# Moving the last two batches' layer-norm roots from ScalarE to GpSimd and rescheduling their routing, ranking and placing into the expert tile loop

A Trainium2 kernel in raw Bass, reviewed for correctness before it was run.

## The reference

~~~python
import numpy as np
import jax
import jax.numpy as jnp
def _softmax(x, axis=-1):
    return jax.nn.softmax(x, axis=axis)
def _gelu(x):
    return jax.nn.gelu(x, approximate=True)
def _silu(x):
    return jax.nn.silu(x)
def _sigmoid(x):
    return jax.nn.sigmoid(x)
def _layernorm(x, axis=-1, eps=1e-05):
    m = jnp.mean(x, axis=axis, keepdims=True)
    v = jnp.var(x, axis=axis, keepdims=True)
    return (x - m) / jnp.sqrt(v + eps)
def _scatter_add(tgt, idx, src, axis=0):
    return tgt.at[idx].add(src)
def _segment_sum(src, seg, n):
    return jax.ops.segment_sum(src, seg, n)
kernel_name = 'mk_seq_postln_d1_jaxref_r8_6c5482'
def setup_inputs(seed: int=0):
    np.random.seed(seed)
    _w = jnp.asarray
    def _L0_attn_setup():
        import jax, jax.numpy as jnp
        import numpy as np
        B, T, C, R = (8, 128, 128, 64)
        EPS = 1e-05
        key = jax.random.key(seed)
        ks = jax.random.split(key, 8)
        x = jax.random.normal(ks[0], (B, T, C), dtype=jnp.float32)
        W_attn = jax.random.normal(ks[1], (3 * C, C), dtype=jnp.float32) * 0.02
        W_proj = jax.random.normal(ks[2], (C, C), dtype=jnp.float32) * 0.02
        lora_attn_A = jax.random.normal(ks[3], (C, R), dtype=jnp.float32) * 0.02
        lora_attn_B = jax.random.normal(ks[4], (R, 3 * C), dtype=jnp.float32) * 0.02
        lora_proj_A = jax.random.normal(ks[5], (C, R), dtype=jnp.float32) * 0.02
        lora_proj_B = jax.random.normal(ks[6], (R, C), dtype=jnp.float32) * 0.02
        bn_gamma = jnp.ones((3 * C,), dtype=jnp.float32)
        bn_beta = jnp.zeros((3 * C,), dtype=jnp.float32)
        return {'x': x, 'W_attn': W_attn, 'W_proj': W_proj, 'lora_attn_A': lora_attn_A, 'lora_attn_B': lora_attn_B, 'lora_proj_A': lora_proj_A, 'lora_proj_B': lora_proj_B, 'bn_gamma': bn_gamma, 'bn_beta': bn_beta}
    _L0_attn_in = _L0_attn_setup()
    def _L0_ffn_setup():
        import jax, jax.numpy as jnp
        import numpy as np
        B, S, D, E, H, K = (4, 256, 128, 8, 512, 2)
        EPS = 1e-06
        def _ln(x, scale, bias):
            m = jnp.mean(x, axis=-1, keepdims=True)
            v = jnp.mean(jnp.square(x - m), axis=-1, keepdims=True)
            return (x - m) * jax.lax.rsqrt(v + EPS) * scale + bias
        key = jax.random.key(seed)
        ks = jax.random.split(key, 4)
        s1 = 1.0 / np.sqrt(D)
        s2 = 1.0 / np.sqrt(H)
        return {'x': jax.random.normal(ks[0], (B, S, D), jnp.float32), 'router_ln_scale': jnp.ones((D,), jnp.float32), 'router_ln_bias': jnp.zeros((D,), jnp.float32), 'router_w': jax.random.normal(ks[1], (E, D), jnp.float32) * s1, 'router_b': jnp.zeros((E,), jnp.float32), 'expert_ln_scale': jnp.ones((E, D), jnp.float32), 'expert_ln_bias': jnp.zeros((E, D), jnp.float32), 'w1': jax.random.normal(ks[2], (E, H, D), jnp.float32) * s1, 'b1': jnp.zeros((E, H), jnp.float32), 'w2': jax.random.normal(ks[3], (E, D, H), jnp.float32) * s2, 'b2': jnp.zeros((E, D), jnp.float32)}
    _L0_ffn_in = _L0_ffn_setup()
    _d = {'L0_attn_x': _L0_attn_in['x'], 'L0_attn_W_attn': _L0_attn_in['W_attn'], 'L0_attn_W_proj': _L0_attn_in['W_proj'], 'L0_attn_lora_attn_A': _L0_attn_in['lora_attn_A'], 'L0_attn_lora_attn_B': _L0_attn_in['lora_attn_B'], 'L0_attn_lora_proj_A': _L0_attn_in['lora_proj_A'], 'L0_attn_lora_proj_B': _L0_attn_in['lora_proj_B'], 'L0_attn_bn_gamma': _L0_attn_in['bn_gamma'], 'L0_attn_bn_beta': _L0_attn_in['bn_beta'], 'L0_ffn_router_ln_scale': _L0_ffn_in['router_ln_scale'], 'L0_ffn_router_ln_bias': _L0_ffn_in['router_ln_bias'], 'L0_ffn_router_w': _L0_ffn_in['router_w'], 'L0_ffn_router_b': _L0_ffn_in['router_b'], 'L0_ffn_expert_ln_scale': _L0_ffn_in['expert_ln_scale'], 'L0_ffn_expert_ln_bias': _L0_ffn_in['expert_ln_bias'], 'L0_ffn_w1': _L0_ffn_in['w1'], 'L0_ffn_b1': _L0_ffn_in['b1'], 'L0_ffn_w2': _L0_ffn_in['w2'], 'L0_ffn_b2': _L0_ffn_in['b2']}
    _x0 = _d['L0_attn_x']
    _d['L0_attn_x'] = jax.random.normal(jax.random.fold_in(jax.random.key(seed), 1), (32, 256, 128), dtype=_x0.dtype)
    del _x0
    return _d
def reference(L0_attn_x, L0_attn_W_attn, L0_attn_W_proj, L0_attn_lora_attn_A, L0_attn_lora_attn_B, L0_attn_lora_proj_A, L0_attn_lora_proj_B, L0_attn_bn_gamma, L0_attn_bn_beta, L0_ffn_router_ln_scale, L0_ffn_router_ln_bias, L0_ffn_router_w, L0_ffn_router_b, L0_ffn_expert_ln_scale, L0_ffn_expert_ln_bias, L0_ffn_w1, L0_ffn_b1, L0_ffn_w2, L0_ffn_b2):
    def _L0_attn_ref(x, W_attn, W_proj, lora_attn_A, lora_attn_B, lora_proj_A, lora_proj_B, bn_gamma, bn_beta):
        import jax, jax.numpy as jnp
        import numpy as np
        B, T, C, R = (8, 128, 128, 64)
        EPS = 1e-05
        Bb, Tt, Cc = x.shape
        Wm_attn = W_attn + (lora_attn_A @ lora_attn_B).reshape(W_attn.shape)
        xa = jnp.einsum('btc,dc->btd', x, Wm_attn)
        mean = xa.mean(axis=(0, 1))
        var = xa.var(axis=(0, 1))
        xa = (xa - mean) * jax.lax.rsqrt(var + EPS) * bn_gamma + bn_beta
        q, k, v = jnp.split(xa, 3, axis=-1)
        scale = 1.0 / jnp.sqrt(jnp.asarray(Cc, dtype=x.dtype))
        att = jnp.einsum('btc,bsc->bts', q, k) * scale
        causal = jnp.tril(jnp.ones((Tt, Tt), dtype=bool))
        att = jnp.where(causal[None, :, :], att, -jnp.inf)
        att = jax.nn.softmax(att, axis=-1)
        y = jnp.einsum('bts,bsc->btc', att, v)
        y = jnp.einsum('btc,dc->btd', y, W_proj)
        Wm_proj = W_proj + (lora_proj_A @ lora_proj_B).reshape(W_proj.shape)
        y = jnp.einsum('btc,dc->btd', y, Wm_proj)
        return y
    def _L0_ffn_ref(x, router_ln_scale, router_ln_bias, router_w, router_b, expert_ln_scale, expert_ln_bias, w1, b1, w2, b2):
        import jax, jax.numpy as jnp
        import numpy as np
        B, S, D, E, H, K = (4, 256, 128, 8, 512, 2)
        EPS = 1e-06
        def _ln(x, scale, bias):
            m = jnp.mean(x, axis=-1, keepdims=True)
            v = jnp.mean(jnp.square(x - m), axis=-1, keepdims=True)
            return (x - m) * jax.lax.rsqrt(v + EPS) * scale + bias
        orig_shape = x.shape
        xf = x.reshape(-1, D)
        T = xf.shape[0]
        logits = _ln(xf, router_ln_scale, router_ln_bias) @ router_w.T + router_b
        probs = jax.nn.softmax(logits, axis=-1)
        topw, topi = jax.lax.top_k(probs, K)
        topw = topw / jnp.sum(topw, axis=-1, keepdims=True)
        gates = jnp.zeros((T, E), xf.dtype).at[jnp.arange(T)[:, None], topi].set(topw)
        def expert(ls, lb, W1, B1, W2, B2):
            h = jax.nn.gelu(_ln(xf, ls, lb) @ W1.T + B1, approximate=False)
            return h @ W2.T + B2
        ys = jax.vmap(expert)(expert_ln_scale, expert_ln_bias, w1, b1, w2, b2)
        out = jnp.einsum('te,etd->td', gates, ys)
        return out.reshape(orig_shape)
    x = L0_attn_x
    x = _layernorm(x + _L0_attn_ref(x, L0_attn_W_attn, L0_attn_W_proj, L0_attn_lora_attn_A, L0_attn_lora_attn_B, L0_attn_lora_proj_A, L0_attn_lora_proj_B, L0_attn_bn_gamma, L0_attn_bn_beta), axis=-1)
    x = _layernorm(x + _L0_ffn_ref(x, L0_ffn_router_ln_scale, L0_ffn_router_ln_bias, L0_ffn_router_w, L0_ffn_router_b, L0_ffn_expert_ln_scale, L0_ffn_expert_ln_bias, L0_ffn_w1, L0_ffn_b1, L0_ffn_w2, L0_ffn_b2), axis=-1)
    return x
_drawn_inputs = setup_inputs
def setup_inputs(seed=0):
    import zlib
    import numpy as np
    out = dict(_drawn_inputs(seed))
    spreads = {'L0_attn_bn_gamma': (1.0, 0.6),
     'L0_attn_bn_beta': (0.0, 0.1),
     'L0_ffn_router_ln_scale': (1.0, 0.2),
     'L0_ffn_router_ln_bias': (0.0, 0.1),
     'L0_ffn_router_b': (0.0, 0.1),
     'L0_ffn_expert_ln_scale': (1.0, 0.2),
     'L0_ffn_expert_ln_bias': (0.0, 0.1),
     'L0_ffn_b1': (0.0, 0.1),
     'L0_ffn_b2': (0.0, 0.1)}
    factors = {'L0_attn_lora_attn_A': 3.675,
     'L0_attn_lora_attn_B': 2.988,
     'L0_attn_lora_proj_A': 4.241,
     'L0_attn_lora_proj_B': 4.139}
    for name, (base, spread) in spreads.items():
        noise = np.random.default_rng([zlib.crc32(name.encode()), seed]).standard_normal(out[name].shape)
        drawn = base * np.exp(spread * noise) if base else spread * noise
        out[name] = jnp.asarray(drawn.astype(out[name].dtype))
    for name, factor in factors.items():
        out[name] = (out[name] * factor).astype(out[name].dtype)
    return out
~~~

## The kernel before

This version passed the check below.

Parts that the change does not touch are left out, as marked.

~~~python
import math
from contextlib import ExitStack
import concourse.bass as bass
from concourse import mybir
F32 = mybir.dt.float32
BF16 = mybir.dt.bfloat16
F16 = mybir.dt.float16
I32 = mybir.dt.int32
U32 = mybir.dt.uint32
ALU = mybir.AluOpType
ACT = mybir.ActivationFunctionType
AXX = mybir.AxisListType.X
P = 128
MASKED = -1e30
EPS_BN = 1e-5
EPS_POST = 1e-5
EPS_FFN = 1e-6
class Progress:
    def __init__(self, eng, sem):
        self.eng, self.sem, self.base, self.n = eng, sem, 0, 0
    def did(self, ins):
        ins.then_inc(self.sem, 1)
        self.n += 1
    def settle(self, at=None):
        self.eng.wait_ge(self.sem, self.base + (self.n if at is None else at))
def wait(eng, sem, value):
    if isinstance(value, int) and value <= 0:
        return
    eng.wait_ge(sem, value)
def run_steps(eng, step, total, unroll, front, back, progress=None, per_loop=0):
    loops = (total - front - back) // unroll
    for k in range(front):
# ... lines 33 to 46 left out
def build(nc, x, x_t, wide, low, r_b, w1_t, b1_rows, w2_t, b2, out):
    NB, T, C = x.shape
    _, E, H = w1_t.shape
    R = low.shape[0]
    HC = H // P
    NTOK = NB * T
    NT = NTOK // P
    TPB = T // P
    CAP = NTOK + P
    DUMMY = E * CAP
# ... lines 57 to 59 left out
    NTILE = 2 * N1
    N_UP = NTILE0 + 2 * (E - 1)
    PARTS = (E + 1, 2 * E + 1)
    NPART = PARTS[1]
# ... lines 64 to 66 left out
    XW = TOK + 1
    W1 = XW - DATA
    VW = E + P
    W2 = 2 * P + 3
    G2, SQ0, TOK2 = 2 * P, 2 * P + 1, 2 * P + 2
    TRASH = DUMMY + E * P
    queue1 = nc.dram_tensor("queue1", [DUMMY + E * P, W1], F32, kind="Internal").ap()
    queue2 = nc.dram_tensor("queue2", [TRASH + 2 * E * P, W2], F32, kind="Internal").ap()
    with ExitStack() as ctx:
        def sb(name, shape, dt=F32):
            return ctx.enter_context(nc.sbuf_tensor(name, shape, dt))
        def sem(name):
            return ctx.enter_context(nc.semaphore(name))
        bank = [ctx.enter_context(nc.psum_tensor(f"bank{i}", [P, 512], F32)) for i in range(8)]
# ... lines 81 to 113 left out
        N_SMALL, N_WARM = 3, 7
# ... lines 115 to 117 left out
        CH = 4
        NCH = NT // CH
# ... lines 120 to 122 left out
        XT_B = 4
# ... lines 124 to 146 left out
        MSQ, SCALE, MEAN_Y, SQ, SHIFT = range(5)
# ... lines 148 to 155 left out
        MT = sb("MT", [P, P])
# ... lines 157 to 177 left out
        U = 4
# ... lines 179 to 186 left out
        SCAT = 16 * TPB
# ... lines 188 to 191 left out
        ohr = sb("ohr", [P, TPB, 2, E])
        (s_z, s_v, s_zs, s_vs, s_sc, s_mx, s_p, s_pt, s_pts, s_y, s_oh, s_rk, s_pos, s_mv6, s_ln, s_rr, s_ge,
         s_yr) = [sem(n) for n in (
            "s_z", "s_v", "s_zs", "s_vs", "s_sc", "s_mx", "s_p", "s_pt", "s_pts", "s_y", "s_oh", "s_rk",
            "s_pos", "s_mv6", "s_ln", "s_rr", "s_ge", "s_yr")]
        s_scat = [sem("s_scat0"), sem("s_scat1")]
        n0_h = sb("n0_h", [P, 2 * E], F16)
        n0 = sb("n0", [P, 2, E])
        base = sb("base", [P, 2, 2, NPART])
        FULL, UP, ALL = range(3)
# ... lines 202 to 212 left out
        picked = sb("picked", [P, 2, 2, 2, NPART])
        tab_p = sb("tab_p", [P, 2, 2, 2])
        tab = sb("tab", [1, 2, NTILE], I32)
        tab_row, tab_e = tab[:, 0, :], tab[:, 1, :]
        ends_i = sb("ends_i", [1, 2 * E], I32)
        gd = sb("gd", [P, NT])
        e_col = sb("e_col", [P, TPB])
        s_n0, s_tot, s_tabp, s_tabt, s_tab, s_pad, s_zero, s_n0t = [sem(n) for n in (
            "s_n0", "s_tot", "s_tabp", "s_tabt", "s_tab", "s_pad", "s_zero", "s_n0t")]
        s_rows, s_pad2 = [sem(n) for n in ("s_rows", "s_pad2")]
        PROLOGUE, EARLY = 3, (1, 2)
        FOLD_AT = 6
        LIST_AT, LIST_STEPS, TAKE_AT = 8, 12, 22
        PE_STEP_AT_TILE = {2: NB + 2, 4: NB + 3}
        DVE_STEP_AT_TILE = {1: NB + 2, 3: NB + 3}
        COUNT0 = NB0 + 3
        LATE_GE = 2
        CARRY_AHEAD = 2
        s_padd = sem("s_padd")
        XR, WR = 16, 4
        xg = sb("xg", [P, XR, W2])
        xg_int = xg[:].bitcast(I32)
        xgT = late([P, 2, P])
        w1c = late([P, WR, H])
        hs = late([P, 2, HC, P])
        orow = late([P, XR, W2])
        orow_int = orow.bitcast(I32)
        yt = sb("yt", [P, 2, P])
        zt = sb("zt", [P, 4, P])
        st_z, mv_z = sb("st_z", [P, 4, 6]), sb("mv_z", [P, 4, 2])
        ve_z, r_z = sb("ve_z", [P, 4]), sb("r_z", [P, 4])
        neg_half = sb("neg_half", [P, 3])
        eps_0, eps_1 = sb("eps_0", [P, 1]), sb("eps_1", [P, 1])
        s_xg = [sem(f"s_xg{i}") for i in range(XR)]
        s_yo = [sem(f"s_yo{i}") for i in range(XR)]
        s_xn, s_gm, s_ac = sem("s_xn"), sem("s_gm"), sem("s_ac")
        s_ve, s_pw, s_on = sem("s_ve"), sem("s_pw"), sem("s_on")
        s_gt, s_gts, s_w1s, s_h, s_hs, s_yy, s_ys = [sem(n) for n in (
            "s_gt", "s_gts", "s_w1s", "s_h", "s_hs", "s_yy", "s_ys")]
        BY_SP, BY_ACT = 3, 3
        s_w1d = [sem(f"s_w1d{i}") for i in range(BY_SP)]
        ln_z = sb("ln_z", [P, 4])
        s_ra = sem("s_ra")
        s_own_pool = sem("s_own_pool")
        def own_wait(eng, s_own):
            eng.sem_inc(s_own, 1)
        zero_col = sb("zero_col", [P, 1])
        def x_row(b, t):
            return x_all[:, b * TPB + t, DATA:DATA + P]
        def x_cols(b, t, first, end):
            return x_all[:, b * TPB + t, first:end]
        def of_batch(b):
            return slice(b * TPB, (b + 1) * TPB)
        block = ctx.enter_context(nc.Block())
        @block.sync
        def _(sp):
            def load_chunk(c):
                sp.dma_start(x_all[:, c * CH:(c + 1) * CH, DATA:DATA + P], x_chunks[c]).then_inc(s_x[c], 16)
            def load_columns(c):
                here = slice(c * XT_B * T, (c + 1) * XT_B * T)
# ... lines 273 to 287 left out
            def pad(e, second):
                n = E + e if second else e
                end = sp.value_load(ends_i[0:1, n:n + 1], min_val=e * CAP, max_val=e * CAP + NTOK)
                rows = (pad2_rows if second else pad_rows)[:, e, :]
                sp.dma_start((queue2 if second else queue1)[bass.ds(end, P), :], rows).then_inc(s_padd, 16)
            def load_rows(j):
                slot = j % XR
# ... lines 295 to 328 left out
            sp.wait_ge(s_padd, 16 * 2 * E)
            for j in range(N1 + NTILE0, NTILE):
                load_rows(j)
            rows_written(NTILE)
        @block.gpsimd
        def _(pool):
            pg = Progress(pool, s_pool)
            pool.memset(warm[:], 0.0).then_inc(s_warm, 1)
            pool.memset(x_all[:, :, MEAN:MEAN + 1], 1.0).then_inc(s_one, 1)
            pg.did(pool.memset(ones[:], 1.0))
            pg.did(pool.memset(ones_b[:], 1.0))
# ... lines 340 to 350 left out
            for g in range(2):
                last = PARTS[g] - 1
                pg.did(pool.iota(look[:, g, 0, 1, 0:last], [[0, g + 1], [1, E]], base=0, channel_multiplier=0,
                                 allow_small_or_imprecise_dtypes=True))
                pg.did(pool.iota(look[:, g, 1, 1, 0:last], [[0, g + 1], [1, E]], base=0, channel_multiplier=0,
                                 allow_small_or_imprecise_dtypes=True))
                pg.did(pool.memset(look[:, g, :, 1, last:last + 1], E - 1.0))
                pg.did(pool.memset(base[:, g, :, last:last + 1], float(DUMMY)))
                pg.did(pool.memset(start[:, g, :, 0:1], float(g * NTILE0)))
            pg.did(pool.memset(neg_half[:], -0.5))
            pg.did(pool.iota(x_int[:, :, TOK], [[P, NT]], base=0, channel_multiplier=1))
            pg.did(pool.memset(e_col[:], math.e))
            pg.did(pool.memset(eps_0[:], EPS_POST))
            pg.did(pool.memset(eps_1[:], EPS_POST * EPS_FFN))
            pg.did(pool.iota(j_iota[:], [[NTILE0, 2]], base=0, channel_multiplier=1, allow_small_or_imprecise_dtypes=True))
            pg.did(pool.iota(part[:], [[0, 1]], base=0, channel_multiplier=1, allow_small_or_imprecise_dtypes=True))
            for c in range(2):
                pg.did(pool.iota(base[:, 0, c, 0:E], [[CAP, E]], base=0, channel_multiplier=0,
                                 allow_small_or_imprecise_dtypes=True))
            pg.settle()
            pg.did(pool.affine_select(out=ident[:], in_=ones[:], pattern=[[-1, P]], compare_op=ALU.is_equal,
                                      fill=0.0, base=0, channel_multiplier=1))
            pg.did(pool.affine_select(out=mask[:, 0:P], in_=mask[:, 0:P], pattern=[[-1, P]], compare_op=ALU.is_ge,
                                      fill=MASKED, base=0, channel_multiplier=1))
            for n in range(3):
# ... lines 376 to 386 left out
                                 base=TRASH + first, channel_multiplier=1))
                pg.did(pool.iota(pad2_rows[:].bitcast(I32)[:, :, TOK2:TOK2 + 1], [[P, E], [0, 1]],
                                 base=NTOK + first, channel_multiplier=1))
                pg.settle()
            pg.did(pool.memset(pad_rows[:], 0.0))
            pg.did(pool.memset(pad2_rows[:], 0.0))
            pg.settle()
            pg.did(pool.memset(pad_rows[:, :, ROOT0 - DATA:ROOT0 - DATA + 1], 1.0))
            pg.did(pool.memset(pad2_rows[:, :, SQ0:SQ0 + 1], 1.0))
            number_pads(0)
            pool.sem_inc(s_rows, 1)
            pool.wait_ge(s_var, 1)
            pool.tensor_tensor(rstd[:], bn[:, MSQ, :], neg_half[:], ALU.pow).then_inc(s_rstd, 1)
            def second_pads():
                pool.wait_ge(s_zero, 32)
                number_pads(E * P)
                pool.sem_inc(s_pad2, 1)
            def part_transfers():
                pg.settle()
                pg.did(pool.memset(idle[:, 0:3, :], 0.0))
            def gate(b):
                here = of_batch(b)
                pool.wait_ge(s_oh, b + 1)
                pg.did(pool.tensor_tensor(x_all[:, here, GE], e_col[:], gd[:, here], ALU.pow))
            def scatter(b):
                if b < NB - LATE_GE:
                    pool.wait_ge(s_ge, b + 1)
                else:
                    gate(b)
                pool.wait_ge(s_pos, b + 1)
                for t in range(TPB):
                    part_transfers()
                    own_wait(pool, s_own_pool)
                    pool.indirect_dma_start(
                        out=queue1, out_offset=bass.IndirectOffsetOnAxis(x_int[:, b * TPB + t, POS1:POS1 + 1], 0),
                        in_=x_all[:, b * TPB + t, DATA:DATA + W1], in_offset=None).then_inc(s_scat[b >= NB0], 16)
            carried = {}
            def carry(j):
                slot = j % XR
                pool.wait_ge(s_gm, j + 1)
                sd = xg[:, slot, ROOT0 - DATA:ROOT0 - DATA + 1]
                pg.did(pool.tensor_tensor(orow[:, slot, SQ0:SQ0 + 1], sd, sd, ALU.mult))
                pg.did(pool.tensor_copy(orow_int[:, slot, TOK2:TOK2 + 1],
# ... lines 430 to 440 left out
            def root(j):
                pool.wait_ge(s_ve, j - N1 + 1)
                at = slice(j % 4, j % 4 + 1)
                pool.tensor_tensor(r_z[:, at], ve_z[:, at], neg_half[:, 0:1], ALU.pow).then_inc(s_pw, 1)
            def send_out(j):
                slot = j % XR
                pool.wait_ge(s_on, j - N1 + 1)
                own_wait(pool, s_own_pool)
                pool.indirect_dma_start(
                    out=out, out_offset=bass.IndirectOffsetOnAxis(xg_int[:, slot, TOK2:TOK2 + 1], 0),
                    in_=orow[:, slot, 0:P], in_offset=None).then_inc(s_yo[slot], 16)
            def first_pass(j):
                if j + CARRY_AHEAD < N1:
                    carry(j + CARRY_AHEAD)
                send_on(j)
            BETWEEN = 3
            for b in range(NB):
                scatter(b)
                if b == NB0:
                    second_pads()
                if b == NB - BETWEEN:
                    for j in range(CARRY_AHEAD):
                        carry(j)
                if b >= NB - BETWEEN:
                    first_pass(b - (NB - BETWEEN))
            for j in range(BETWEEN, N1):
                first_pass(j)
            for j in range(N1, NTILE):
                if j < NTILE - BY_ACT:
                    root(j)
                if j > N1:
                    send_out(j - 1)
            send_out(NTILE - 1)
        s_fold_pe, s_fold_dve = sem("s_fold_pe"), sem("s_fold_dve")
        @block.tensor
        def _(pe):
# ... lines 477 to 481 left out
            def fold_round(r):
                wait(pe, s_fold_dve, r)
                if r == 0:
# ... lines 485 to 487 left out
                    last = mm(bank[2][:, 0:P], pB, pAT, start=True, stop=True)
                else:
                    pe.wait_ge(s_const, 1)
                    mm(bank[2][:, P:2 * P], wp, wpmT[:], start=True, stop=True)
# ... lines 492 to 498 left out
            ROUND_AFTER_CHUNK = {4: 0, 9: 1}
            def fold_w1(e):
                pe.wait_ge(s_w1[e // 3], 16 * len(range(E)[e // 3 * 3:e // 3 * 3 + 3]))
                if e == 0:
                    pe.wait_ge(s_fl, 1)
                    pe.wait_ge(s_b1s, 1)
                wait(pe, s_wc, e if e > W1_FIRST else e - W1_FIRST + 1)
                mm(fold_bank(e)[:], fold_l[:, e, :], w1r[:, e], start=True, stop=False)
                mm(fold_bank(e)[:], pick_b[:, e, :], b1s[:], start=False, stop=True).then_inc(s_wt, 1)
# ... lines 508 to 571 left out
            def attend(b):
# ... lines 573 to 579 left out
                mm(bank[5][:, VW:2 * VW], prT[:, s, 1, :], v1, start=False, stop=True).then_inc(s_y, 1)
            def rank(b):
                pe.wait_ge(s_oh, b + 1)
                wait(pe, s_pos, b)
# ... lines 584 to 590 left out
            def first_steps():
# ... lines 592 to 614 left out
                make_v(3)
            def attend_step(k, q, use, known):
                has = {d: 0 <= k - d < NB for d in (-1, 1, 4)}
                ahead = k + 1
# ... lines 619 to 628 left out
                if has[-1]:
                    make_v(ahead)
                    scores(ahead, ahead % 2)
                if has[1]:
                    attend(k - 1)
                if W1_FIRST <= k - FOLD_AT + W1_FIRST < E:
                    fold_w1(k - FOLD_AT + W1_FIRST)
                if known == COUNT0:
                    pe.wait_ge(s_wc, E)
                    pe.wait_ge(s_n0, 1)
                    mm(bank[6][:, 0:2 * E], ones_h[:], n0_h[:], start=True, stop=True).then_inc(s_n0t, 1)
                if known == COUNT0 + 7:
                    spread_table(0)
            def spread_table(g):
# ... lines 643 to 650 left out
            for k in range(PROLOGUE, NB):
                attend_step(k, k % U, k // U, k)
            def ffn_step(k, q, use, known):
                if known is None or known >= 2:
                    e = pe.value_load(tab_e[0:1, bass.ds(k - 2, 1)], min_val=0, max_val=E - 1)
                if known is None or known < NTILE:
                    slot = k % XR
                    if k < N1:
                        pe.wait_ge(s_xn, k + 1)
                    else:
                        pe.wait_ge(s_xg[slot], k // XR * 16 + 16)
                    wait(pe, s_gts, k - 1)
                    tr(bank[q % 2][:, 0:P], (orow if k < N1 else xg)[:, slot, 0:P], ident[:]).then_inc(s_gt, 1)
                if known is None or 0 <= known - 1 < NTILE:
                    j, s = k - 1, (q - 1) % 2
                    pe.wait_ge(s_gts, j + 1)
                    if j < BY_SP:
                        pe.wait_ge(s_w1d[j], 16)
                    else:
                        pe.wait_ge(s_w1s, j - BY_SP + 1)
                    wait(pe, s_hs, j - 1)
                    for h in range(HC):
                        last = mm(bank[2 + s][:, h * P:(h + 1) * P], w1c[:, (q - 1) % WR, h * P:(h + 1) * P],
                                  xgT[:, s, :], start=True, stop=True)
                    last.then_inc(s_h, 1)
                if known in PE_STEP_AT_TILE:
                    step = PE_STEP_AT_TILE[known]
                    attend_step(step, step % U, 0, step)
                if known is None or 0 <= known - 2 < NTILE:
                    j, s = k - 2, q % 2
                    if j == 0:
                        keep_warm(3)
                    pe.wait_ge(s_hs, j + 1)
                    wait(pe, s_ys, j - 1)
                    if known == 3:
                        pe.wait_ge(s_yr, NB)
                    for h in range(HC):
                        last = mm(bank[4 + s][:, 0:P], hs[:, s, h, :],
                                  w2T[:, bass.ds(e, 1), h, :].rearrange("p a d -> p (a d)"),
                                  start=(h == 0), stop=(h == HC - 1))
                    last.then_inc(s_yy, 1)
                if known == 7:
                    pe.wait_ge(s_pos, NB)
                    count_batch(NB - 1).then_inc(s_tot, 1)
                if known == TAKE_AT - 2:
                    spread_table(1)
                if known is not None and known + 1 == NTILE0:
                    pe.wait_ge(s_tab, 2)
            def last_steps():
                rank(NB - 4)
                turn_p(NB - 1)
                pe.wait_ge(s_zs, NB)
                ffn_step(0, 0, 0, 0)
                attend(NB - 1)
                pe.wait_ge(s_vs, NB)
                ffn_step(1, 1, 0, 1)
                rank(NB - 3)
            def keep_warm(n):
                for _ in range(n):
                    mm(bank[6][:, 0:P], warm[:], warm[:], start=True, stop=True)
            last_steps()
            pe.wait_ge(s_tab, 1)
            keep_warm(8)
            pe.wait_ge(s_w2, 16 * E)
            for k in range(2, NTILE + 2):
                ffn_step(k, k % (2 * WR), k // (2 * WR), k)
        @block.scalar
        def _(act):
            def cp(out_, in_, bias=0.0):
                return act.activation(out_, in_, ACT.Identity, bias=bias)
            act.dma_start(low_s[:], low).then_inc(s_small, 16)
            act.dma_start(wide_s[:], wide).then_inc(s_small, 16)
            act.dma_start(rb[:], r_b.unsqueeze(0)).then_inc(s_small, 16)
            act.preload_act_table_set("natural_log_exp_and_others")
            act.wait_ge(s_x[4], 16)
            act.dma_start(b1f[:], b1_rows).then_inc(s_b1f, 16)
# ... lines 727 to 742 left out
            def copy_v(b):
                act.wait_ge(s_v, b + 1)
                wait(act, s_y, b - U + 1)
                from_x = bank[1][:, 0:2 * (E + VW)].rearrange("p (t c) -> p t c", t=TPB)
                cp(x_all[:, of_batch(b), 0:E], from_x[:, :, 0:E])
                cp(vs[:, b % U], from_x[:, :, E:E + VW]).then_inc(s_vs, 1)
            def roots(b, gated=None):
                s = b % 2
                act.wait_ge(s_mv6, b + 1)
                var = x_all[:, of_batch(b), ROOT]
                act.activation(lnv[:, s, :, 1], var, ACT.Ln, bias=eps_0[:])
                act.activation(lnv[:, s, :, 0], var, ACT.Ln, bias=eps_1[:],
                               scale=1.0 + EPS_FFN).then_inc(s_ln, 1)
                if gated is not None:
                    gate(gated)
                act.wait_ge(s_ln, b + 1)
                act.activation(x_all[:, of_batch(b), ROOT:ROOT0 + 1], lnv[:, s], ACT.Exp, scale=-0.5).then_inc(s_rr, 1)
            def copy_p(b):
                act.wait_ge(s_pt, b + 1)
# ... lines 762 to 772 left out
            def first_steps():
# ... lines 774 to 780 left out
                copy_v(1)
                roots(0)
                copy_p(1)
                copy_z(3)
                exponentials(2)
                copy_v(2)
                copy_v(3)
            def attend_step(k):
                has = {d: 0 <= k - d < NB for d in (-1, 0, 1, 2, 4)}
                if has[-1]:
                    copy_z(k + 1)
                if has[1]:
                    copy_p(k - 1)
                if has[-1]:
                    copy_v(k + 1)
                if W1_FIRST <= k - 1 - FOLD_AT + W1_FIRST < E:
                    copy_w1(k - 1 - FOLD_AT + W1_FIRST)
                if has[0]:
                    exponentials(k)
                if has[2]:
                    roots(k - 2, k - 4 if has[4] else None)
            def gate(b):
                act.wait_ge(s_oh, b + 1)
                act.activation(x_all[:, of_batch(b), GE], gd[:, of_batch(b)], ACT.Exp).then_inc(s_ge, 1)
            first_steps()
            for k in range(PROLOGUE, NB):
                attend_step(k)
            AHEAD = 2
            assert AHEAD + 1 == BY_SP
            def fetch_w1(k, q):
                e = act.value_load(tab_e[0:1, bass.ds(k, 1)], min_val=0, max_val=E - 1)
                wait(act, s_h, k - WR + 1)
                cp(w1c[:, q % WR, :], w1T[:, bass.ds(e, 1), :].rearrange("p a h -> p (a h)"),
                   bias=zero_col[:]).then_inc(s_w1s, 1)
            def copy_turned(k, q):
                act.wait_ge(s_gt, k + 1)
                wait(act, s_h, k - 1)
                cp(xgT[:, q % 2, :], bank[q % 2][:, 0:P], bias=one_col[:]).then_inc(s_gts, 1)
            def last_steps():
                copy_p(NB - 1)
                copy_turned(0, 0)
                roots(NB - 2)
                gate(NB - 4)
                copy_turned(1, 1)
                roots(NB - 1)
                gate(NB - 3)
                act.wait_ge(s_tab, 1)
            def ffn_step(k, q, use, known):
                if 2 <= k < NTILE:
                    copy_turned(k, q)
                if 1 <= k < NTILE - AHEAD:
                    fetch_w1(k + AHEAD, q + AHEAD)
                if known is None or 0 <= known - 1 < NTILE:
                    j, s = k - 1, (q - 1) % 2
                    act.wait_ge(s_h, j + 1)
                    wait(act, s_yy, j - 1)
                    act.activation(hs[:, s].rearrange("p h t -> p (h t)"), bank[2 + s][:], ACT.Gelu).then_inc(s_hs, 1)
            last_steps()
            act.preload_act_table_set("gelu_and_others")
            def root(j):
                n = j - (NTILE - BY_ACT)
                at = slice(j % 4, j % 4 + 1)
                act.wait_ge(s_ve, j - N1 + 1)
                act.activation(ln_z[:, at], ve_z[:, at], ACT.Ln, bias=zero_col[:]).then_inc(s_ln, 1)
                act.wait_ge(s_ln, NB + n + 1)
                act.activation(r_z[:, at], ln_z[:, at], ACT.Exp, scale=-0.5).then_inc(s_ra, 1)
            LOOP = 2 * WR
            for k in range(NTILE + 1):
                if k + AHEAD == NTILE0:
                    act.wait_ge(s_tab, 2)
                ffn_step(k, k % LOOP, k // LOOP, k)
            act.preload_act_table_set("natural_log_exp_and_others")
            for j in range(NTILE - BY_ACT, NTILE):
                root(j)
        @block.vector
        def _(v):
# ... lines 857 to 860 left out
            def fold_round(r):
                v.wait_ge(s_fold_pe, r + 1)
                if r == 0:
# ... lines 864 to 866 left out
                    op(v.tensor_tensor(wpmT[:], bank[2][:, 0:P], wpT, ALU.add))
                else:
                    op(v.tensor_copy(wp2T[:, E:VW], bank[2][:, P:2 * P]))
                    op(v.tensor_copy(wp2[:], bank[2][:, 2 * P:3 * P]))
# ... lines 871 to 911 left out
            pg.settle()
            v.tensor_tensor(bn[:, MSQ, :], bn[:, MSQ, :], bn[:, SQ, :], ALU.subtract).then_inc(s_var, 1)
            v.wait_ge(s_wr, 1)
            op(v.tensor_copy(wp2T[:, 0:E], bank[2][:, 3 * P + 2 * E:3 * P + 3 * E]))
            v.wait_ge(s_rstd, 1)
            op(v.tensor_tensor(bn[:, SCALE, :], rstd[:], gb[:, 0, :], ALU.mult))
            pg.settle()
# ... lines 919 to 943 left out
            def split_constant(n):
                op(v.tensor_copy(cvp[:, n, :], cv[:]))
                pg.settle()
                op(v.tensor_copy(cv3[32 * n:32 * n + 1, :].rearrange("p (t c) -> p t c", t=TPB)[:, :, E:E + VW],
                                 cvp[32 * n:32 * n + 1, n, :].unsqueeze(1).to_broadcast([1, TPB, VW])))
                if n < 2:
                    op(v.tensor_tensor(cv[:], cv[:], cvp[:, n, :], ALU.subtract))
# ... lines 951 to 953 left out
            def one_hots(b):
                return oh_all[:, of_batch(b), :, :]
            def row_max(b):
                s = b % 2
# ... lines 958 to 966 left out
            def residual(b):
# ... lines 968 to 973 left out
                last.then_inc(s_yr, 1)
                v.wait_ge(s_yr, b + 1)
                for t in range(TPB):
                    op(v.bn_stats(st6[:, t, :], x_row(b, t)))
                pg.settle()
                for t in range(TPB):
                    last = v.bn_aggr(x_cols(b, t, MEAN, MEAN + 2), st6[:, t, :])
                last.then_inc(s_mv6, 1)
            def logits(b, t):
                op(v.scalar_tensor_tensor(out=lg[:, t, :], in0=x_cols(b, t, 0, E), scalar=x_cols(b, t, ROOT, ROOT + 1),
                                          in1=r_bias[:], op0=ALU.mult, op1=ALU.add))
            def route(b):
                v.wait_ge(s_rr, b + 1)
                for t in range(TPB):
                    logits(b, t)
                pg.settle()
                for t in range(TPB):
                    op(v.max(mx8[:, t, :], lg[:, t, :]))
                pg.settle()
                op(v.tensor_tensor(gd[:, of_batch(b)], mx8[:, :, 1], mx8[:, :, 0], ALU.subtract))
                for t in range(TPB):
                    op(v.max_index(ix8[:, t, :], mx8[:, t, :], lg[:, t, :]))
                pg.settle()
                v.tensor_tensor(one_hots(b), iota_e[:].unsqueeze(1).unsqueeze(1).to_broadcast([P, TPB, 2, E]),
                                ix8[:, :, 0:2].unsqueeze(3).to_broadcast([P, TPB, 2, E]),
                                ALU.is_equal).then_inc(s_oh, 1)
            def place(b):
                v.wait_ge(s_rk, b + 1)
                op(v.tensor_tensor(ohr[:], one_hots(b), rkb, ALU.mult))
                pg.settle()
                with nc.allow_low_precision(reason="whole numbers below 2**24"):
                    v.tensor_reduce(x_int[:, of_batch(b), POS1:POS2 + 1], ohr[:], AXX, ALU.add).then_inc(s_pos, 1)
            def first_steps():
                row_max(0)
                for n in range(1, 3):
                    split_constant(n)
                v.sem_inc(s_cv, 1)
                row_max(1)
                invert(0)
                residual(0)
                row_max(2)
                invert(1)
                route(0)
                place(0)
            def attend_step(k, q, use, known):
                has = {d: 0 <= k - d < NB for d in (0, 1, 2, 3, 4)}
                has[3] = has[3] and k - 3 > EARLY[-1]
                has[4] = has[4] and k - 4 > EARLY[-1]
                if known >= COUNT0:
                    list_first_group(2 * (known - COUNT0))
                b2, s2, b3, s3, b4 = k - 2, k % 2, k - 3, (k - 3) % 2, k - 4
                if known == COUNT0 + 9:
                    take_table(0)
                if has[0]:
                    row_max(k)
                if has[2]:
                    v.wait_ge(s_y, b2 + 1)
                    pg.settle()
                    for t in range(TPB):
# ... lines 1033 to 1035 left out
                    last.then_inc(s_yr, 1)
                if has[3]:
                    v.wait_ge(s_rr, b3 + 1)
                    for t in range(TPB):
                        logits(b3, t)
                    made_lg = pg.n
                if has[2]:
                    v.wait_ge(s_yr, b2 + 1)
                    for t in range(TPB):
                        op(v.bn_stats(st6[:, t, :], x_row(b2, t)))
                    made_st = pg.n
                if has[3]:
                    pg.settle(made_lg)
                    for t in range(TPB):
                        op(v.max(mx8[:, t, :], lg[:, t, :]))
                    made_mx = pg.n
                if has[2]:
                    pg.settle(made_st)
                    for t in range(TPB):
                        last = v.bn_aggr(x_cols(b2, t, MEAN, MEAN + 2), st6[:, t, :])
                    last.then_inc(s_mv6, 1)
                if has[3]:
                    pg.settle(made_mx)
                    op(v.tensor_tensor(gd[:, of_batch(b3)], mx8[:, :, 1], mx8[:, :, 0], ALU.subtract))
                    for t in range(TPB):
                        op(v.max_index(ix8[:, t, :], mx8[:, t, :], lg[:, t, :]))
                    made_ix = pg.n
                if has[4]:
                    v.wait_ge(s_rk, b4 + 1)
                    op(v.tensor_tensor(ohr[:], one_hots(b4), rkb, ALU.mult))
# ... lines 1066 to 1071 left out
                if has[4]:
                    pg.settle(made_ohr)
                    with nc.allow_low_precision(reason="whole numbers below 2**24"):
                        v.tensor_reduce(x_int[:, of_batch(b4), POS1:POS2 + 1], ohr[:], AXX, ALU.add).then_inc(s_pos, 1)
                if has[1]:
                    invert(k - 1)
# ... lines 1078 to 1083 left out
            N_TILES = (NTILE0, N1 - NTILE0)
# ... lines 1085 to 1155 left out
            PARTS_OF_TABLE = (spread_parts, compare_parts, count_parts, pick_part, take_part, sum_part, finish_table)
# ... lines 1157 to 1188 left out
            LAST = 3
# ... lines 1190 to 1194 left out
            def normalise(j):
                slot = j % XR
                v.wait_ge(s_xg[slot], j // XR * 16 + 16)
                v.tensor_scalar(orow[:, slot, 0:P], xg[:, slot, 0:P], xg[:, slot, MEAN - DATA:MEAN - DATA + 1],
                                xg[:, slot, ROOT - DATA:ROOT - DATA + 1], ALU.subtract, ALU.mult).then_inc(s_xn, 1)
            def column(j, c):
                return xg[:, j % XR, c - DATA:c - DATA + 1]
# ... lines 1202 to 1227 left out
            def variance(j):
                pg.settle()
                v.scalar_tensor_tensor(out=ve_z[:, j % 4:j % 4 + 1], in0=xg[:, j % XR, SQ0:SQ0 + 1], scalar=EPS_POST,
                                       in1=mv_z[:, j % 4, 1:2], op0=ALU.mult, op1=ALU.add).then_inc(s_ve, 1)
            def finish(j):
                if j < NTILE - BY_ACT:
                    v.wait_ge(s_pw, j - N1 + 1)
                else:
                    v.wait_ge(s_ra, j - (NTILE - BY_ACT) + 1)
                v.tensor_scalar(orow[:, j % XR, 0:P], zt[:, j % 4, :], mv_z[:, j % 4, 0:1], r_z[:, j % 4:j % 4 + 1],
                                ALU.subtract, ALU.mult).then_inc(s_on, 1)
            def ffn_step(k):
                ahead, j = k + 1, k - LAST
                if ahead < N1:
                    if ahead > 2:
                        normalise(ahead)
                    gate_sum(ahead)
                if 0 <= j < NTILE:
                    add_bias(j)
                if ahead < N1:
# ... lines 1248 to 1250 left out
                if 0 <= j < N1:
                    first_result(j)
                if N1 <= j < NTILE:
                    total(j)
                if N1 <= j - 1:
# ... lines 1256 to 1261 left out
                    variance(j - 1)
            for j in range(2):
                normalise(j)
                attend_step(NB + j, (NB + j) % U, 0, NB + j)
            normalise(2)
            for j in range(2):
                gate_sum(j)
                gate_invert(j)
                gate_second(j)
            v.wait_ge(s_go, 16)
            for k in range(1, NTILE + LAST + 1):
                ffn_step(k)
                if k in DVE_STEP_AT_TILE:
                    step = DVE_STEP_AT_TILE[k]
                    attend_step(step, step % U, 0, step)
                list_second_group(k - LIST_AT)
                if k == TAKE_AT:
                    take_table(1)
            finish(NTILE - 1)
NAMES = ("x", "W_attn", "W_proj", "lora_attn_A", "lora_attn_B", "lora_proj_A", "lora_proj_B", "bn_gamma", "bn_beta")
FFN_NAMES = ("router_ln_scale", "router_ln_bias", "router_w", "router_b", "expert_ln_scale", "expert_ln_bias",
             "w1", "b1", "w2", "b2")
def kernel(**inputs):
    import numpy as np
    import concourse.bacc as bacc
    from concourse.bass_utils import run_bass_kernel_spmd
    nc = bacc.Bacc("TRN2", target_bir_lowering=False, num_devices=1)
# ... lines 1289 to 1312 left out
    for name, a in laid.items():
        arrays[name] = np.ascontiguousarray(a)
        args.append(nc.dram_tensor(name, a.shape, mybir.dt.from_np(a.dtype), kind="ExternalInput").ap())
    shape = inputs["L0_attn_x"].shape
    n_tok = shape[0] * shape[1]
    out = nc.dram_tensor("out", [n_tok + 2 * n_exp * P, width], F32, kind="ExternalOutput").ap()
# ... lines 1319 to 1322 left out
~~~

## The change

The change clears ScalarE's path from attention into the expert tiles. The roots of the last two batches are computed on GpSimd with `pow` in `late_roots`, and the gates of two more batches move there too (`LATE_GE = 4`). ScalarE can then load the Gelu table before `last_steps` and reach the first tile sooner. Routing, ranking and placing of those two batches become explicit entries at chosen tiles. The second table's listing moves four tiles later to match, and a warm-up run of matmuls is dropped.

~~~diff
--- before.py
+++ after.py
@@ -221,13 +221,17 @@
             "s_n0", "s_tot", "s_tabp", "s_tabt", "s_tab", "s_pad", "s_zero", "s_n0t")]
         s_rows, s_pad2 = [sem(n) for n in ("s_rows", "s_pad2")]
         PROLOGUE, EARLY = 3, (1, 2)
         FOLD_AT = 6
-        LIST_AT, LIST_STEPS, TAKE_AT = 8, 12, 22
-        PE_STEP_AT_TILE = {2: NB + 2, 4: NB + 3}
-        DVE_STEP_AT_TILE = {1: NB + 2, 3: NB + 3}
+        LIST_AT, LIST_STEPS, TAKE_AT = 12, 12, 26
+        LATE_ROOTS = 2
+        ROOTS_BEFORE = {NB - 6: NB - 2, NB - 5: NB - 1}
+        RANK_AT_TILE = {6: NB - 2, 8: NB - 1}
+        ROUTE_AT_TILE = {4: NB - 2, 6: NB - 1}
+        PLACE_AT_TILE = {7: NB - 2, 9: NB - 1}
+        COUNT_AT = 11
         COUNT0 = NB0 + 3
-        LATE_GE = 2
+        LATE_GE = 4
         CARRY_AHEAD = 2
         s_padd = sem("s_padd")
         XR, WR = 16, 4
         xg = sb("xg", [P, XR, W2])
@@ -240,9 +244,11 @@
         yt = sb("yt", [P, 2, P])
         zt = sb("zt", [P, 4, P])
         st_z, mv_z = sb("st_z", [P, 4, 6]), sb("mv_z", [P, 4, 2])
         ve_z, r_z = sb("ve_z", [P, 4]), sb("r_z", [P, 4])
-        neg_half = sb("neg_half", [P, 3])
+        neg_half = sb("neg_half", [P, 4])
+        late_ve, late_scale, late_eps = [sb(n, [P, TPB, 2]) for n in ("late_ve", "late_scale", "late_eps")]
+        s_rl = sem("s_rl")
         eps_0, eps_1 = sb("eps_0", [P, 1]), sb("eps_1", [P, 1])
         s_xg = [sem(f"s_xg{i}") for i in range(XR)]
         s_yo = [sem(f"s_yo{i}") for i in range(XR)]
         s_xn, s_gm, s_ac = sem("s_xn"), sem("s_gm"), sem("s_ac")
@@ -359,8 +365,12 @@
                 pg.did(pool.memset(start[:, g, :, 0:1], float(g * NTILE0)))
             pg.did(pool.memset(neg_half[:], -0.5))
             pg.did(pool.iota(x_int[:, :, TOK], [[P, NT]], base=0, channel_multiplier=1))
             pg.did(pool.memset(e_col[:], math.e))
+            pg.did(pool.memset(late_scale[:, :, 0:1], 1.0 + EPS_FFN))
+            pg.did(pool.memset(late_scale[:, :, 1:2], 1.0))
+            pg.did(pool.memset(late_eps[:, :, 0:1], EPS_POST * EPS_FFN))
+            pg.did(pool.memset(late_eps[:, :, 1:2], EPS_POST))
             pg.did(pool.memset(eps_0[:], EPS_POST))
             pg.did(pool.memset(eps_1[:], EPS_POST * EPS_FFN))
             pg.did(pool.iota(j_iota[:], [[NTILE0, 2]], base=0, channel_multiplier=1, allow_small_or_imprecise_dtypes=True))
             pg.did(pool.iota(part[:], [[0, 1]], base=0, channel_multiplier=1, allow_small_or_imprecise_dtypes=True))
@@ -395,9 +405,9 @@
             pg.did(pool.memset(pad2_rows[:, :, SQ0:SQ0 + 1], 1.0))
             number_pads(0)
             pool.sem_inc(s_rows, 1)
             pool.wait_ge(s_var, 1)
-            pool.tensor_tensor(rstd[:], bn[:, MSQ, :], neg_half[:], ALU.pow).then_inc(s_rstd, 1)
+            pool.tensor_tensor(rstd[:], bn[:, MSQ, :], neg_half[:, 0:3], ALU.pow).then_inc(s_rstd, 1)
             def second_pads():
                 pool.wait_ge(s_zero, 32)
                 number_pads(E * P)
                 pool.sem_inc(s_pad2, 1)
@@ -452,10 +462,21 @@
             def first_pass(j):
                 if j + CARRY_AHEAD < N1:
                     carry(j + CARRY_AHEAD)
                 send_on(j)
+            def late_roots(b):
+                pool.wait_ge(s_mv6, b + 1)
+                var = x_all[:, of_batch(b), ROOT:ROOT + 1].to_broadcast([P, TPB, 2])
+                pg.did(pool.tensor_tensor(late_ve[:], var, late_scale[:], ALU.mult))
+                pg.settle()
+                pg.did(pool.tensor_tensor(late_ve[:], late_ve[:], late_eps[:], ALU.add))
+                pg.settle()
+                pool.tensor_tensor(x_all[:, of_batch(b), ROOT:ROOT0 + 1], late_ve[:],
+                                   neg_half[:].rearrange("p (t n) -> p t n", t=TPB), ALU.pow).then_inc(s_rl, 1)
             BETWEEN = 3
             for b in range(NB):
+                if b in ROOTS_BEFORE:
+                    late_roots(ROOTS_BEFORE[b])
                 scatter(b)
                 if b == NB0:
                     second_pads()
                 if b == NB - BETWEEN:
@@ -672,11 +693,10 @@
                     for h in range(HC):
                         last = mm(bank[2 + s][:, h * P:(h + 1) * P], w1c[:, (q - 1) % WR, h * P:(h + 1) * P],
                                   xgT[:, s, :], start=True, stop=True)
                     last.then_inc(s_h, 1)
-                if known in PE_STEP_AT_TILE:
-                    step = PE_STEP_AT_TILE[known]
-                    attend_step(step, step % U, 0, step)
+                if known in RANK_AT_TILE:
+                    rank(RANK_AT_TILE[known])
                 if known is None or 0 <= known - 2 < NTILE:
                     j, s = k - 2, q % 2
                     if j == 0:
                         keep_warm(3)
@@ -688,9 +708,9 @@
                         last = mm(bank[4 + s][:, 0:P], hs[:, s, h, :],
                                   w2T[:, bass.ds(e, 1), h, :].rearrange("p a d -> p (a d)"),
                                   start=(h == 0), stop=(h == HC - 1))
                     last.then_inc(s_yy, 1)
-                if known == 7:
+                if known == COUNT_AT:
                     pe.wait_ge(s_pos, NB)
                     count_batch(NB - 1).then_inc(s_tot, 1)
                 if known == TAKE_AT - 2:
                     spread_table(1)
@@ -709,9 +729,8 @@
                 for _ in range(n):
                     mm(bank[6][:, 0:P], warm[:], warm[:], start=True, stop=True)
             last_steps()
             pe.wait_ge(s_tab, 1)
-            keep_warm(8)
             pe.wait_ge(s_w2, 16 * E)
             for k in range(2, NTILE + 2):
                 ffn_step(k, k % (2 * WR), k // (2 * WR), k)
         @block.scalar
@@ -818,26 +837,24 @@
                 cp(xgT[:, q % 2, :], bank[q % 2][:, 0:P], bias=one_col[:]).then_inc(s_gts, 1)
             def last_steps():
                 copy_p(NB - 1)
                 copy_turned(0, 0)
-                roots(NB - 2)
-                gate(NB - 4)
                 copy_turned(1, 1)
-                roots(NB - 1)
-                gate(NB - 3)
                 act.wait_ge(s_tab, 1)
             def ffn_step(k, q, use, known):
                 if 2 <= k < NTILE:
                     copy_turned(k, q)
-                if 1 <= k < NTILE - AHEAD:
+                if 1 < k < NTILE - AHEAD:
                     fetch_w1(k + AHEAD, q + AHEAD)
                 if known is None or 0 <= known - 1 < NTILE:
                     j, s = k - 1, (q - 1) % 2
                     act.wait_ge(s_h, j + 1)
                     wait(act, s_yy, j - 1)
                     act.activation(hs[:, s].rearrange("p h t -> p (h t)"), bank[2 + s][:], ACT.Gelu).then_inc(s_hs, 1)
+                if k == 1:
+                    fetch_w1(k + AHEAD, q + AHEAD)
+            act.preload_act_table_set("gelu_and_others")
             last_steps()
-            act.preload_act_table_set("gelu_and_others")
             def root(j):
                 n = j - (NTILE - BY_ACT)
                 at = slice(j % 4, j % 4 + 1)
                 act.wait_ge(s_ve, j - N1 + 1)
@@ -982,9 +999,12 @@
             def logits(b, t):
                 op(v.scalar_tensor_tensor(out=lg[:, t, :], in0=x_cols(b, t, 0, E), scalar=x_cols(b, t, ROOT, ROOT + 1),
                                           in1=r_bias[:], op0=ALU.mult, op1=ALU.add))
             def route(b):
-                v.wait_ge(s_rr, b + 1)
+                if b < NB - LATE_ROOTS:
+                    v.wait_ge(s_rr, b + 1)
+                else:
+                    v.wait_ge(s_rl, b - (NB - LATE_ROOTS) + 1)
                 for t in range(TPB):
                     logits(b, t)
                 pg.settle()
                 for t in range(TPB):
@@ -1016,8 +1036,9 @@
                 route(0)
                 place(0)
             def attend_step(k, q, use, known):
                 has = {d: 0 <= k - d < NB for d in (0, 1, 2, 3, 4)}
+                has[3] = has[3] and k - 3 < NB - LATE_ROOTS
                 has[3] = has[3] and k - 3 > EARLY[-1]
                 has[4] = has[4] and k - 4 > EARLY[-1]
                 if known >= COUNT0:
                     list_first_group(2 * (known - COUNT0))
@@ -1270,11 +1291,12 @@
                 gate_second(j)
             v.wait_ge(s_go, 16)
             for k in range(1, NTILE + LAST + 1):
                 ffn_step(k)
-                if k in DVE_STEP_AT_TILE:
-                    step = DVE_STEP_AT_TILE[k]
-                    attend_step(step, step % U, 0, step)
+                if k in PLACE_AT_TILE:
+                    place(PLACE_AT_TILE[k])
+                if k in ROUTE_AT_TILE:
+                    route(ROUTE_AT_TILE[k])
                 list_second_group(k - LIST_AT)
                 if k == TAKE_AT:
                     take_table(1)
             finish(NTILE - 1)
~~~

## The check

The check is the build for the chip, then a run in the instruction-level simulator with its race detector on. The run must end, and the outputs must be finite and agree with the reference within bounds. The ways it can end:

A. it passes
B. a data race: two accesses to the same memory (SBUF, PSUM or DRAM) that nothing orders, a PSUM bank conflict among them
C. a semaphore race: a wait that different increments can meet, or an increment or clear that is not ordered with a wait and can change what the wait sees
D. deadlock or hang: instructions wait on each other for ever, whether the build finds the cycle, the simulator stops, or the run times out
E. NaN or inf turns up in an output or on the way
F. wrong values: finite, but they differ from the reference by more than the check allows
G. a read of memory that was never written or still holds another tile's data, or an access out of bounds
H. the build refuses the kernel: no space, an operand or instruction that the hardware rules do not allow, or a check of the builder such as low-precision accumulation
I. the chip stops the program with an error

## The review, before the run

Numbers: x is (32, 256, 128), so NB = 32 and TPB = 2.

**Semaphores whose increment count changed, the riskiest area**

- `s_ge`: ScalarE's `attend_step` gates batches 0..NB-5, which is 28 increments. GpSimd waits for `b + 1` only when `b < NB - LATE_GE`, so at most 28. Safe.
- `s_rr`: `roots(0)` plus `roots(1)`..`roots(NB-3)` give 30. `route` and `attend_step` wait for at most 30, because `route` now waits on `s_rl` for the last two batches and `has[3]` in `attend_step` now stops at NB-3. Safe.
- `s_rl`: two increments, with waits for 1 and 2. Safe.
- `s_ln`: each `roots(b)` increments it once. There used to be 32 calls; removing `roots(NB - 2)` and `roots(NB - 1)` from `last_steps` leaves 30. `late_roots` increments `s_rl`, not `s_ln`.
  - ScalarE's `root(j)` for the last `BY_ACT` tiles is untouched. It issues one Ln with `.then_inc(s_ln, 1)` and then `act.wait_ge(s_ln, NB + n + 1)`.
  - For n = 0 the semaphore holds 30 + 1 = 31 and the wait asks for 33.
  - The next increments come from later `root` calls on the same engine, behind this wait. No other code shown raises `s_ln`, and the old count of exactly 32 made the old wait exact.
  - ScalarE stops there and `s_ra` stays 0. VectorE's `finish(NTILE - 3)` waits on `s_ra`, so `s_on` stops. GpSimd's `send_out(NTILE - 3)` then never issues, and the program cannot end.

**Order across engines before that point**

- GpSimd waits for `s_mv6` 31 before `scatter(NB-6)` and for 32 before `scatter(NB-5)`. VectorE supplies these in steps NB and NB+1, which need `s_y` and first-group rows, not those scatters. No cycle.
- `route(NB-2)` after tile 4 precedes `rank(NB-2)` at PE tile 6. `place(NB-2)` follows at VectorE tile 7.
- `route(NB-1)` at 6, `rank(NB-1)` at 8, `place(NB-1)` at 9, and the count at PE tile 11 form a forward chain. `add_bias(j)` at tile j+3 needs only PE trip j+2, so neither engine waits on the other's future.
- GpSimd is held until VectorE tile 9 for `scatter(NB-1)`. The row buffers have 16 slots, so the tiles up to there do not need its sends.
- The list runs over tiles 12..23, spread at 24, take at 26. This needs `NTILE0` above about 27. Its definition is not shown.

**Data ordering**

- `late_ve` has `pg.settle()` between its in-place steps. Its reuse by the second call is ordered because `scatter` settles on a GpSimd memset issued after the first `pow`.
- The root columns reach the scatter DMA through `s_rl`, `route`, `s_oh` and `gate`. The gate write is counted by `pg` and settled in `part_transfers`.
- `rank` still waits on `s_oh` and `s_pos`, so its PSUM region is not overwritten before `place` reads it. The remaining `keep_warm(3)` still follows `s_tab`.
- Moving `fetch_w1(3)` behind the first Gelu keeps the `s_w1s` order.

**Shapes and numerics**

- `neg_half` has four columns, viewed as [P, 2, 2]; the old three-column use is sliced.
- `late_scale` and `late_eps` match the old pairs: slot 0 has 1 + EPS_FFN with the product epsilon, slot 1 has 1 with EPS_POST. All are set before a settle.
- Identity copies under the Gelu table are sound: the Trainium skill's "ScalarE: Activation LUTs" page lists identity among the functions present in every set.

**Least trusted place:** the absolute target `NB + n + 1` on `s_ln`. It still counts two root calls that no longer run on ScalarE.

Chances: A 3%, B 2%, C 1%, D 91%, E 0.5%, F 1%, G 0.5%, H 0.5%, I 0.5%.

Forecast: D.

## The result

The version deadlocked.

~~~text
DeadlockException: Deadlock detected!
simulate(): machine quiescent with 17 timeline(s) still parked — deadlock:
  core 0 I-16211: parked on SemWait { wait: SyncWait { sync_type: semaphore, id: 166, ant_name: Some("s_ln"), wait_mode: sem_ge_imm, wait_value: Some(33), wait_reg: None }, receive_overhead_ns: 8 }
  core 0 I-16213: parked on DeviceAcquire { device: Engine { engine: Activation, component: WAIT_STAGE }, role: OTHER, parts: DeviceParts { mask: 65535, mode: 0 } }
  core 0 I-16215: parked on DeviceAcquire { device: Engine { engine: Activation, component: WAIT_STAGE }, role: OTHER, parts: DeviceParts { mask: 65535, mode: 0 } }
  core 0 I-16217: parked on DeviceAcquire { device: Engine { engine: Activation, component: WAIT_STAGE }, role: OTHER, parts: DeviceParts { mask: 65535, mode: 0 } }
  core 0 I-16219: parked on DeviceAcquire { device: Engine { engine: Activation, component: WAIT_STAGE }, role: OTHER, parts: DeviceParts { mask: 65535, mode: 0 } }
  core 0 I-21158: parked on SemWait { wait: SyncWait { sync_type: semaphore, id: 232, ant_name: Some("s_ra"), wait_mode: sem_ge_imm, wait_value: Some(1), wait_reg: None }, receive_overhead_ns: 7 }
  core 0 I-21160: parked on DeviceAcquire { device: Engine { engine: DVE, component: WAIT_STAGE }, role: OTHER, parts: DeviceParts { mask: 65535, mode: 0 } }
  core 0 I-21162: parked on DeviceAcquire { device: Engine { engine: DVE, component: WAIT_STAGE }, role: OTHER, parts: DeviceParts { mask: 65535, mode: 0 } }
  core 0 I-21164: parked on DeviceAcquire { device: Engine { engine: DVE, component: WAIT_STAGE }, role: OTHER, parts: DeviceParts { mask: 65535, mode: 0 } }
  core 0 I-21166: parked on DeviceAcquire { device: Engine { engine: DVE, component: WAIT_STAGE }, role: OTHER, parts: DeviceParts { mask: 65535, mode: 0 } }
  core 0 I-21168: parked on DeviceAcquire { device: Engine { engine: DVE, component: WAIT_STAGE }, role: OTHER, parts: DeviceParts { mask: 65535, mode: 0 } }
  core 0 I-21170: parked on DeviceAcquire { device: Engine { engine: DVE, component: WAIT_STAGE }, role: OTHER, parts: DeviceParts { mask: 65535, mode: 0 } }
  core 0 I-21174: parked on DeviceAcquire { device: Engine { engine: Activation, component: WAIT_STAGE }, role: OTHER, parts: DeviceParts { mask: 65535, mode: 0 } }
  core 0 I-21175: parked on DeviceAcquire { device: Engine { engine: DVE, component: WAIT_STAGE }, role: OTHER, parts: DeviceParts { mask: 65535, mode: 0 } }
[cut]
~~~

## The repair

A later version passed the same check. Against the failing version:

~~~diff
--- before.py
+++ after.py
@@ -853,19 +853,19 @@
                 if k == 1:
                     fetch_w1(k + AHEAD, q + AHEAD)
             act.preload_act_table_set("gelu_and_others")
             last_steps()
             def root(j):
                 n = j - (NTILE - BY_ACT)
                 at = slice(j % 4, j % 4 + 1)
                 act.wait_ge(s_ve, j - N1 + 1)
                 act.activation(ln_z[:, at], ve_z[:, at], ACT.Ln, bias=zero_col[:]).then_inc(s_ln, 1)
-                act.wait_ge(s_ln, NB + n + 1)
+                act.wait_ge(s_ln, NB - LATE_ROOTS + n + 1)
                 act.activation(r_z[:, at], ln_z[:, at], ACT.Exp, scale=-0.5).then_inc(s_ra, 1)
             LOOP = 2 * WR
             for k in range(NTILE + 1):
                 if k + AHEAD == NTILE0:
                     act.wait_ge(s_tab, 2)
                 ffn_step(k, k % LOOP, k // LOOP, k)
             act.preload_act_table_set("natural_log_exp_and_others")
             for j in range(NTILE - BY_ACT, NTILE):
                 root(j)
~~~

## Why

**The lines.** `s_ln` is one running count shared by two kinds of ScalarE call.
- `roots(b)` raises it once, on its second Ln.
- The tail function `root(j)` raises it once per tile for the last `BY_ACT` = 3 tiles, then waits with `act.wait_ge(s_ln, NB + n + 1)`. The `NB` in that target stands for "all calls of `roots` so far".

The change deletes `roots(NB - 2)` and `roots(NB - 1)` from ScalarE's `last_steps`. Their replacement, `late_roots` on GpSimd, raises `s_rl` instead. The target in `root` was left as it was.

**The arithmetic.** NB is 32. Before the change the calls were:
- `roots(0)` in `first_steps`;
- `roots(k - 2)` for k = 3..31 in `attend_step`, which is batches 1 to 29;
- two in `last_steps`.

That makes 32. For n = 0, 1, 2 the tail waited for 33, 34, 35, and each tail Ln brought the count to exactly that value. After the change there are 30 calls. The first tail Ln, in the call with j = NTILE - 3 and n = 0, makes 31, and the wait that follows it still asks for 33.

**The order.** On ScalarE the code runs Ln (n = 0), the wait for 33, Exp (n = 0), then Ln (n = 1) and Ln (n = 2). The wait is short by two, and the only increments that could supply them are the two Lns behind it in ScalarE's own stream. ScalarE therefore waits on itself.

The Exp behind the wait is also the first increment of `s_ra`. On VectorE, `finish(NTILE - 3)` waits with `v.wait_ge(s_ra, j - (NTILE - BY_ACT) + 1)`, which is 1. That increment never comes.

**The message.** The tool shows both. I-16211 is parked on `s_ln` with `wait_value: Some(33)`, and I-21158 is parked on `s_ra` with `wait_value: Some(1)`. The other lines printed are instructions parked on `WAIT_STAGE` of Activation or DVE, which fits a queue held up behind those two waits. The list is cut, so GpSimd's state at `send_out` is not shown.

**The repair.** It changes one line, to `act.wait_ge(s_ln, NB - LATE_ROOTS + n + 1)`. With `LATE_ROOTS` = 2 the targets are 31, 32, 33, equal to the count after each tail Ln.

This is a cure and does not merely silence the check. The wait exists so that Exp reads `ln_z` after Ln has written it. At most 30 increments can come from `roots`, so 31 cannot be met without the tail's own Ln. Using `LATE_ROOTS` also ties the target to the constant that says how many calls moved away.

**Not involved.** The failing version and the passing one differ in that line alone. The rest of the change therefore stands as written: `late_roots`, `LATE_GE = 4`, the tile tables for routing, ranking and placing, the moved listing steps, the earlier Gelu table load, the delayed `fetch_w1` and the dropped `keep_warm(8)`.

**Not settled.** The message prints no current value of `s_ln`; 31 comes from counting calls. Lines 774 to 780, inside ScalarE's `first_steps`, are left out, but the old version passing with targets 33 to 35, and the repair passing with 31 to 33, agree with 32 and 30 calls.

## On a chip

A chip would hang too: ScalarE would wait for a semaphore value that only its own later instructions can produce, and the run would end in the execution timeout. This rests on the code's counts and on the Trainium skill's "Debugging Trainium Hangs" page, which lists an unsatisfiable set of semaphore waits as a cause of kernel hangs; no chip run is shown.

## The review in hindsight

The review named both the fault and the letter. The deciding step was to list named semaphores whose number of increments the change alters and to recount each one, including `s_ln`, which appears in no changed line of the diff. It then put "For n = 0 the semaphore holds 30 + 1 = 31 and the wait asks for 33" beside the unchanged `act.wait_ge(s_ln, NB + n + 1)`, and checked that the missing increments sit behind the wait on the same engine. The tool printed both the 33 and the stalled `s_ra` wait that the review derived from it; the value 1 of that wait is not in the review.

Its findings on the other semaphores and on the order between engines are borne out by the repaired version, which keeps all of that code and passes. One point was left open: whether the second group's listing ends before tile `NTILE0`, whose definition is left out. The repaired version passing settles that for this check.

## What to carry to other kernels

When calls that raise a semaphore are removed or moved to another engine, search for every wait on that semaphore, including waits in functions the change does not touch, and recompute each absolute target. A target such as `NB + n + 1` hides an assumption about how many earlier calls ran. Write it with a constant that names that number, as the repair does with `LATE_ROOTS`, check that the calls agree with it (here ScalarE's calls of `roots` and the entries of `ROOTS_BEFORE` are not derived from `LATE_ROOTS`), and check that any increment still missing does not lie behind the wait in the same engine's stream.
